# On-device self-test of float32r precision, folded into the last output chunk of the GNN kernel

A Trainium2 kernel in raw Bass, reviewed for correctness before it was run.

## The reference

~~~python
import numpy as np
import jax
import jax.numpy as jnp
def _softmax(x, axis=-1):
    return jax.nn.softmax(x, axis=axis)
def _gelu(x):
    return jax.nn.gelu(x, approximate=True)
def _silu(x):
    return jax.nn.silu(x)
def _sigmoid(x):
    return jax.nn.sigmoid(x)
def _layernorm(x, axis=-1, eps=1e-05):
    m = jnp.mean(x, axis=axis, keepdims=True)
    v = jnp.var(x, axis=axis, keepdims=True)
    return (x - m) / jnp.sqrt(v + eps)
def _scatter_add(tgt, idx, src, axis=0):
    return tgt.at[idx].add(src)
def _segment_sum(src, seg, n):
    return jax.ops.segment_sum(src, seg, n)
kernel_name = 'mk_gnn_preln_d2_gnn_r8_72f52d'
def setup_inputs(seed: int=0):
    np.random.seed(seed)
    _w = jnp.asarray
    def _rec_inputs():
        import jax
        import jax.numpy as jnp
        _gk = jax.random.key(seed)
        x = -0.000202 + 1 * jax.random.normal(jax.random.fold_in(_gk, 1), (6250, 128), jnp.float32)
        _s = jax.random.randint(jax.random.fold_in(_gk, 2), (50000,), 0, 6250, jnp.int32)
        _d = jax.random.randint(jax.random.fold_in(_gk, 3), (50000,), 0, 6250, jnp.int32)
        _loop = jnp.arange(6250, dtype=jnp.int32)
        src = jnp.concatenate([_s, _d, _loop])
        dst = jnp.concatenate([_d, _s, _loop])
        _o = jnp.argsort(dst, stable=True)
        src = src[_o]
        dst = dst[_o]
        return (x, src, dst)
    x, src, dst = _rec_inputs()
    def _L0_gnn_setup():
        import jax, jax.numpy as jnp
        import numpy as np
        N_NODES = 6250
        def _sage_conv(x, src, dst, W_l, W_r, b):
            msg = x[src]
            agg = jax.ops.segment_sum(msg, dst, num_segments=N_NODES)
            cnt = jax.ops.segment_sum(jnp.ones_like(dst, dtype=x.dtype), dst, num_segments=N_NODES)
            agg = agg / jnp.maximum(cnt, 1.0)[:, None]
            return agg @ W_l + x @ W_r + b
        key = jax.random.key(seed)
        ks = jax.random.split(key, 8)
        d_in, d_hid, n_edges = (128, 128, 80000)
        s = 1.0 / np.sqrt(d_in)
        return {'x': jax.random.normal(ks[0], (N_NODES, d_in), dtype=jnp.float32), 'edge_index': jax.random.randint(ks[1], (2, n_edges), 0, N_NODES, dtype=jnp.int64), 'W_l0': jax.random.normal(ks[2], (d_in, d_hid), dtype=jnp.float32) * s, 'W_r0': jax.random.normal(ks[3], (d_in, d_hid), dtype=jnp.float32) * s, 'b0': jnp.zeros((d_hid,), dtype=jnp.float32), 'W_l1': jax.random.normal(ks[4], (d_hid, d_hid), dtype=jnp.float32) * s, 'W_r1': jax.random.normal(ks[5], (d_hid, d_hid), dtype=jnp.float32) * s, 'b1': jnp.zeros((d_hid,), dtype=jnp.float32)}
    _L0_gnn_all = _L0_gnn_setup()
    _L0_gnn_in = {k: v for k, v in _L0_gnn_all.items() if k in ('W_l0', 'W_r0', 'b0', 'W_l1', 'W_r1', 'b1')}
    del _L0_gnn_all
    def _L1_gnn_setup():
        import jax, jax.numpy as jnp
        import numpy as np
        import math
        N = 6250
        E = 100000
        H = 128
        AVG_DEGREE = 16
        key = jax.random.key(seed)
        ks = jax.random.split(key, 6)
        x = jax.random.normal(ks[0], (N, H), dtype=jnp.float32)
        edge_index = jax.random.randint(ks[1], (2, E), 0, N, dtype=jnp.int64)
        W_interact = jax.random.normal(ks[2], (2 * H, H), dtype=jnp.float32) / np.sqrt(2 * H)
        b_interact = jnp.zeros((H,), dtype=jnp.float32)
        W_update = jax.random.normal(ks[3], (H, H), dtype=jnp.float32) / np.sqrt(H)
        b_update = jnp.zeros((H,), dtype=jnp.float32)
        return {'x': x, 'edge_index': edge_index, 'W_interact': W_interact, 'b_interact': b_interact, 'W_update': W_update, 'b_update': b_update}
    _L1_gnn_all = _L1_gnn_setup()
    _L1_gnn_in = {k: v for k, v in _L1_gnn_all.items() if k in ('W_interact', 'b_interact', 'W_update', 'b_update')}
    del _L1_gnn_all
    return {'x': x, 'src': src, 'dst': dst, 'L0_gnn_W_l0': _L0_gnn_in['W_l0'], 'L0_gnn_W_r0': _L0_gnn_in['W_r0'], 'L0_gnn_b0': _L0_gnn_in['b0'], 'L0_gnn_W_l1': _L0_gnn_in['W_l1'], 'L0_gnn_W_r1': _L0_gnn_in['W_r1'], 'L0_gnn_b1': _L0_gnn_in['b1'], 'L1_gnn_W_interact': _L1_gnn_in['W_interact'], 'L1_gnn_b_interact': _L1_gnn_in['b_interact'], 'L1_gnn_W_update': _L1_gnn_in['W_update'], 'L1_gnn_b_update': _L1_gnn_in['b_update']}
def reference(x, src, dst, L0_gnn_W_l0, L0_gnn_W_r0, L0_gnn_b0, L0_gnn_W_l1, L0_gnn_W_r1, L0_gnn_b1, L1_gnn_W_interact, L1_gnn_b_interact, L1_gnn_W_update, L1_gnn_b_update):
    import jax
    import jax.numpy as jnp
    def _L0_gnn_ref(x, edge_index, W_l0, W_r0, b0, W_l1, W_r1, b1):
        import jax, jax.numpy as jnp
        import numpy as np
        N_NODES = 6250
        def _sage_conv(x, src, dst, W_l, W_r, b):
            msg = x[src]
            agg = jax.ops.segment_sum(msg, dst, num_segments=N_NODES)
            cnt = jax.ops.segment_sum(jnp.ones_like(dst, dtype=x.dtype), dst, num_segments=N_NODES)
            agg = agg / jnp.maximum(cnt, 1.0)[:, None]
            return agg @ W_l + x @ W_r + b
        src, dst = (edge_index[0], edge_index[1])
        h = jax.nn.relu(_sage_conv(x, src, dst, W_l0, W_r0, b0))
        h = jax.nn.relu(_sage_conv(h, src, dst, W_l1, W_r1, b1))
        return h
    def _L1_gnn_ref(x, edge_index, W_interact, b_interact, W_update, b_update):
        import jax, jax.numpy as jnp
        import numpy as np
        import math
        N = 6250
        E = 100000
        H = 128
        AVG_DEGREE = 16
        src, dst = (edge_index[0], edge_index[1])
        h_edge = jnp.concatenate([x[src], x[dst]], axis=-1)
        m_ij = jax.nn.relu(h_edge @ W_interact + b_interact)
        m_i = jax.ops.segment_sum(m_ij, src, num_segments=x.shape[0])
        m_i = m_i / jnp.asarray(math.sqrt(AVG_DEGREE), dtype=x.dtype)
        out = x + jax.nn.relu((x + m_i) @ W_update + b_update)
        return out
    edge_index = jnp.stack([src, dst])
    h = jnp.maximum(_layernorm(x, axis=-1), 0.0)
    x = x + _L0_gnn_ref(h, edge_index, L0_gnn_W_l0, L0_gnn_W_r0, L0_gnn_b0, L0_gnn_W_l1, L0_gnn_W_r1, L0_gnn_b1)
    h = jnp.maximum(_layernorm(x, axis=-1), 0.0)
    x = x + _L1_gnn_ref(h, edge_index, L1_gnn_W_interact, L1_gnn_b_interact, L1_gnn_W_update, L1_gnn_b_update)
    return x
_drawn_inputs = setup_inputs
def setup_inputs(seed=0):
    import zlib
    import numpy as np
    out = dict(_drawn_inputs(seed))
    spreads = {'L0_gnn_b0': (0.0, 0.1),
     'L0_gnn_b1': (0.0, 0.1),
     'L1_gnn_b_interact': (0.0, 0.1),
     'L1_gnn_b_update': (0.0, 0.323)}
    factors = {}
    for name, (base, spread) in spreads.items():
        noise = np.random.default_rng([zlib.crc32(name.encode()), seed]).standard_normal(out[name].shape)
        drawn = base * np.exp(spread * noise) if base else spread * noise
        out[name] = jnp.asarray(drawn.astype(out[name].dtype))
    for name, factor in factors.items():
        out[name] = (out[name] * factor).astype(out[name].dtype)
    return out
~~~

## The kernel before

This version passed the check below.

Parts that the change does not touch are left out, as marked.

~~~python
import concourse.bass as bass
from concourse import mybir
from contextlib import ExitStack
from math import sqrt
def gnn_kernel(nc, x, src, dst, W_l0, W_r0, b0, W_l1, W_r1, b1, W_int, b_int, W_upd, b_upd, out):
    f32 = mybir.dt.float32
    i32 = mybir.dt.int32
    f16 = mybir.dt.float16
    f32r = mybir.dt.float32r
    bf16 = mybir.dt.bfloat16
    ALU = mybir.AluOpType
    ACT = mybir.ActivationFunctionType
    AX = mybir.AxisListType
    P = 128
    N, D = x.shape
    E = src.shape[0]
    EPS = 1e-05
    J = 4
    GE = J * P
    NG = -(-E // GE)
    HG = NG // 2
    NTILE = NG * J
    E_SLOTS = NTILE * P
    PAD = N
    ROWS = -(-N // P) * P + P
    NT = ROWS // P
    CT = 5
    CW = CT * P
    NC = NT // CT
    HALF = CW // 2
    FULL = (N // P) * P
    LAST = N - FULL
    LAST_ROWS = ((0, LAST // 16 * 16), (LAST // 16 * 16, LAST))
    G1 = (E - HG * GE) // GE
    TAIL = E - (HG + G1) * GE
    EVEN = G1 // 16 * 16
    BW = 5
    NBIN = N // BW
    UB = 4
    SU = 16
    NS = 16
    NU = NS * SU
    SC = SU * UB * BW
    DENSE = NS * SC
    HI = -(-(N + 1) // P)
    HB = HI * BW
    KW = 1280
    KWIN = 16
    KT = 8
    NK = NTILE // KT
    TERMS = 3
    MAGIC = 12582912.0
    ONE = 65537.0
    DSH = 13
    NOBIN = KW * BW
    SORT = 1024
    KP = E_SLOTS // SORT
    FH = SORT // P
    KEY = 1 << 30
    LANE = 8
    JUNK = 28
    BN = 125
    NB = N // BN
    BE = BN + 1
    TB = 18
    CAP = TB * P
    KU = -(-NB * CAP // SORT)
    PADS = 3
    HH, HL, TH = 7, 8, 16
    HQ = 4
    QT = NTILE // HQ
    SIDE = 3
    GB = 2 * SIDE
    GPB = (TB - GB) // GB
    GT = 1 + GPB
    GW = GT * P
    NGR = NB * GB
    MW = 7
    EB = 3 * CT
    CB = CT * BN
    RS = 9
    SPREAD = 3.7
    EDGES = 5
# ... lines 84 to 88 left out
    def low_windows():
        others, own = (E - N) / N * BN / N, 1
        def below(d, b):
            return others * d + own * min(max(d - BN * b, 0), BN), others * d
        found = {}
        for b in range(NB):
# ... lines 95 to 104 left out
        for t in range(SIDE):
            for i in range(EDGES):
                run = range(cuts[i], cuts[i + 1])
                both = (min(found[b, t][0] for b in run), max(found[b, t][1] for b in run))
                for b in run:
                    found[b, t] = both
# ... lines 111 to 114 left out
    PER = KT * P * N / E
    K0 = int((DENSE - 1 - stray(DENSE)) / PER)
    GD = NK - K0
    FROM = [max(DENSE, int(k * PER - stray(k * PER))) for k in range(K0, NK)]
    KC = sum(n == DENSE for n in FROM)
    RT = 12
    assert all((k + 1) * PER + stray((k + 1) * PER) < n + P <= ROWS for k, n in zip(range(K0, NK), FROM))
    assert FROM[-1] <= N < FROM[-1] + P and 0 < KC < GD
    LOW = low_windows()
    assert max(w1 - w0 for w0, w1 in LOW.values()) <= MW and max(w1 for _, w1 in LOW.values()) <= 12
    def window(b, t):
        return LOW[b, t] if t < SIDE else LOW[NB - 1 - b, TB - 1 - t]
    LAST_BLOCK = [min((c + 1) * CT * P, N) - 1 for c in range(NC)]
    LAST_BLOCK = [node // BN for node in LAST_BLOCK]
    assert LAST_BLOCK[-1] == NB - 1 and LAST_BLOCK[-2] < NB - 3
    ends_at = [c for c in range(NC) if c < 3 or c >= NC - 3]
    END_TILES = (0, 1, 2, TB - 3, TB - 2, TB - 1)
    ctx = ExitStack()
    with ctx:
        start = {}
        def sb(name, shape, dt=f32):
            start[name] = -(-nc.sbuf_base // 32) * 32
            return ctx.enter_context(nc.sbuf_tensor(name, shape, dt))
        def over(name, of, byte, shape):
            return nc.alloc_sbuf_tensor_at(name, shape, f32r, offset=start[of] + byte)
        def sem(name):
            return ctx.enter_context(nc.semaphore(name))
        a_rows = nc.dram_tensor("a_rows", [N, D], f32).ap()
        b_rows = nc.dram_tensor("b_rows", [N, D], f32).ap()
        inv_row = nc.dram_tensor("inv_row", [2 * CW * NC // 2], f32).ap()
        t_rows = nc.dram_tensor("t_rows", [ROWS, TERMS * P], bf16).ap()
        slabs_d = nc.dram_tensor("slabs_d", [NS, 7, P, HI * SC // 7], bf16).ap()
        lim_d = nc.dram_tensor("lim_d", [2, SORT], i32).ap()
        lane_d = nc.dram_tensor("lane_d", [KU * SORT], bf16).ap()
        up_d = nc.dram_tensor("up_d", [KU * SORT], f16).ap()
        down_d = nc.dram_tensor("down_d", [KU * SORT], f16).ap()
        hT = sb("hT", [P, ROWS])
        table = sb("table", [P, NT, TERMS, P], bf16)
        slab = [sb("slab0", [P, HI, SC], bf16), sb("slab1", [P, HI, SC], bf16)]
        hot = sb("hot", [P, 4, (P + HB + 1) * UB], bf16)
        iota_lo = sb("iota_lo", [P, P, UB], bf16)
# ... lines 156 to 158 left out
        cell_hi = sb("cell_hi", [P, KW], bf16)
        cell_lo = sb("cell_lo", [P, KW], bf16)
        cells = sb("cells", [P, KW + KWIN])
        work = sb("work", [P, 3 * KW // 2])
        pairs = sb("pairs", [P, NTILE + 2, 2], i32)
        keys = [sb("keys0", [P, SORT]), sb("keys1", [P, SORT])]
        sgn = sb("sgn", [P, 7])
        sgn_i = sb("sgn_i", [P, 7], i32)
        blk = sb("blk", [P, NTILE], bf16)
        share = sb("share", [P, 64])
        need = sb("need", [P, 64])
        rank = sb("rank", [P, 64, PADS])
        pad_key = sb("pad_key", [P, 64, PADS], i32)
        pad_not = sb("pad_not", [P, 64, PADS], i32)
        lim = sb("lim", [P, 2, FH], i32)
        ends = sb("ends", [P, 2, FH])
        gate = sb("gate", [P, 4])
        trips = sb("trips", [1, 2], i32)
        laps = sb("laps", [1, 2], i32)
        up_c = sb("up_c", [P, 12])
        down_c = sb("down_c", [P, 12])
        quarter = sb("quarter", [P, 1])
        g_node = sb("g_node", [P, 2], i32)
        g_src = sb("g_src", [P, 1])
        col = sb("col", [P, 8])
        flag = sb("flag", [P, 7])
        rounds_i = sb("rounds_i", [1, 1], i32)
        gmin = sb("gmin", [HG, 2])
        diag = sb("diag", [HG, 2, HG])
        gbin = sb("gbin", [P, 2, NK])
        gbin_i = sb("gbin_i", [1, NK], i32)
        ident = sb("ident", [P, P])
        ones = sb("ones", [P, P])
        ones_b = sb("ones_b", [P, 2], bf16)
        wl = [sb("wl0", [P, D]), sb("wl1", [P, D])]
        wr = [sb("wr0", [P, D]), sb("wr1", [P, D])]
        bc = [sb("bc0", [P, 1]), sb("bc1", [P, 1])]
        w_ab = sb("w_ab", [P, 2 * D])
        w_u = sb("w_u", [P, D])
        bias = sb("bias", [P, 2, D])
        stats = sb("stats", [P, NT, 6])
        lnw = sb("lnw", [P, 8, NT])
        inv = sb("inv", [P, 2, SC])
        scaled = sb("scaled", [P, SC])
        icnt = sb("icnt", [P, NC, BW])
        hrow = sb("hrow", [P, 2, CT, D])
        tslot = sb("tslot", [P, 2, CW])
        rest = sb("rest", [P, 2, CW])
        ps = ctx.enter_context(nc.psum_tensor("ps", [P, 8, 512], f32))
# ... lines 208 to 210 left out
        table_f = table[:, :, :, :].rearrange("p t k n -> p (t k n)").bitcast(f32)
        dst_r = table_f[0:HG, 0:2 * GE].rearrange("p (h e) -> p h e", h=2).bitcast(i32)
        src_r = table_f[0:HG, 2 * GE:4 * GE].rearrange("p (h e) -> p h e", h=2).bitcast(i32)
        dst_rf = table_f[0:HG, 4 * GE:6 * GE].rearrange("p (h e) -> p h e", h=2)
        src_rf = table_f[0:HG, 6 * GE:8 * GE].rearrange("p (h e) -> p h e", h=2)
# ... lines 216 to 227 left out
        POOL_EARLY = [k for k in range(NK // 2) if k % 3]
        POOL_LATE = [k for k in range(NK // 2, NK) if k % 3 == 1]
        ACT_PLACES = [k for k in range(NK // 4, NK // 2) if k % 3 == 0] + [k for k in range(NK // 2, NK) if k % 3 == 2]
        DVE_PLACES = [k for k in range(NK // 4) if k % 3 == 0] + [k for k in range(NK // 2, NK) if k % 3 == 0]
        assert sorted(POOL_EARLY + POOL_LATE + ACT_PLACES + DVE_PLACES) == list(range(NK))
        assert NT * D + KW + KWIN <= HI * SC // 2
        assert 7 * NTILE + KWIN * NK <= HI * SC // 2
        five = slab[0][:, :, :].rearrange("p h n -> p (h n)")[:, 0:BW * KW].rearrange("p (k b) -> p k b", k=BW)
        hot_b = hot[:, :, :].rearrange("p s n -> p (s n)")
        lim_row = hot_b[0:1, 0:4 * SORT].bitcast(i32).rearrange("a (l n) -> a l n", l=2)
        work_i = work[:, :].bitcast(i32)
        node_t = work_i[:, 0:KU * FH]
        lane_i = hrow[:, :, :, :].rearrange("p s t f -> p (s t f)").bitcast(i32)[:, 0:KU * FH]
        lane_n = tslot[:, :, :].rearrange("p s n -> p (s n)").bitcast(bf16)[:, 0:SORT]
        up_n = tslot[:, :, :].rearrange("p s n -> p (s n)").bitcast(f16)[:, SORT:2 * SORT]
        down_n = rest[:, :, :].rearrange("p s n -> p (s n)").bitcast(f16)[:, 0:SORT]
        int_n = hrow[:, :, :, :].rearrange("p s t f -> p (s t f)").bitcast(i32)[:, 0:SORT]
        EARLY = 7
        BACK = list(range(EARLY)) + list(range(EARLY + 1, NC)) + [EARLY]
        LAST_COLS = slice(BACK[-1] * CT, (BACK[-1] + 1) * CT)
# ... lines 248 to 251 left out
        RB = TERMS * P
        tail_rows = [[of[:, k * RB:(k + 1) * RB] for of in (
            tslot[:, :, :].rearrange("p s n -> p (s n)").bitcast(bf16),
            rest[:, :, :].rearrange("p s n -> p (s n)").bitcast(bf16)) for k in range(RT // 2)],
            [hot_b[:, k * RB:(k + 1) * RB] for k in range(RT)]]
        hrow_f = hrow[:, :, :, :].rearrange("p s t f -> p (s t f)")
        tail_hot = hrow_f[:, 0:KT * P].bitcast(bf16).rearrange("p (s t n) -> p s t n", s=2, t=KT)
        tail_sum = hrow_f[:, KT * P:KT * P + P]
# ... lines 260 to 265 left out
        end_hot = bt_all[:, o:o + 4 * MW * P].rearrange("p (s w e) -> p s w e", s=4, w=MW)
        assert o + 4 * MW * P <= HI * SC
        assert NT * D + 3 * GW <= HI * SC // 2 and (KU * FH + 2 * GW) * 4 + 24 <= 4 * 3 * KW // 2 and GW <= KW // 2
        msg_hi = over("msg_hi", "slab0", 4 * NT * D, [P, 3, GW])
        lo_two = over("lo_two", "work", -(-4 * KU * FH // 32) * 32, [P, 2, GW])
        lo_one = over("lo_one", "iota_b", 0, [P, 1, GW])
        msg_lo = [lo_two[:, 0, :], lo_two[:, 1, :], lo_one[:, 0, :]]
        row_lane = hot_b[:, 0:2 * CAP].rearrange("p (s n) -> p s n", s=2)
        a_kept = table_f[:, 0:NB * D].rearrange("p (t f) -> p t f", f=D)
        row_hot = table_f[:, NB * D:NB * D + 4 * GW].rearrange("p (s n) -> p s n", s=4)
        rows_g = [of[:, k * GPB * D:(k + 1) * GPB * D].rearrange("p (j f) -> p j f", j=GPB) for of, n in (
            (cells, 5), (cell_hi[:, :].bitcast(f32), 2), (cell_lo[:, :].bitcast(f32), 2)) for k in range(n)]
        blk_hl = [hrow[:, :, :, :].rearrange("p s t f -> p (s t f)").bitcast(bf16)[:, k * NTILE:(k + 1) * NTILE]
                  for k in range(2)]
        hist_hot = [keys[k][:, :].bitcast(bf16)[:, 0:QT * n].rearrange("p (t n) -> p t n", n=n)
# ... lines 281 to 292 left out
        assert o + D + BN + 2 <= KW // 2 and NT == NB
        g_a = inv[:, 0, 0:D]
        g_b = inv[:, 1, 0:D]
        g_msg = scaled[:, 0:D]
        g_hot = scaled[:, D:D + BN]
# ... lines 298 to 315 left out
        ONCE_EDGES, ONCE_FLAGS, ONCE_BLOCKS, ONCE_ENDS = 1, 2, 3, 4
# ... lines 317 to 324 left out
        NS_ = [norm_sems(0), norm_sems(1)]
        PS_ = [prep_sems(0), prep_sems(1)]
        AS = [agg_sems(0), agg_sems(1)]
# ... lines 328 to 356 left out
        f_aok = sem("f_aok")
        f_bok = sem("f_bok")
        f_brest = sem("f_brest")
        f_bmid = sem("f_bmid")
# ... lines 361 to 369 left out
        l_step = [sem(f"l_step{k}") for k in range(2)]
        l_next = [sem(f"l_next{k}") for k in range(2)]
        l_onehot = [sem(f"l_onehot{k}") for k in range(2)]
        l_sum = [sem(f"l_sum{k}") for k in range(2)]
        l_added = [sem(f"l_added{k}") for k in range(2)]
        g_idx = sem("g_idx")
        g_rows = [sem(f"g_rows{k}") for k in range(2)]
        g_step = sem("g_step")
        g_onehot = sem("g_onehot")
        g_next = sem("g_next")
        g_sum = sem("g_sum")
        g_added = sem("g_added")
        e_row = [sem(f"e_row{k}") for k in range(2)]
        e_rowhot = sem("e_rowhot")
        e_endhot = sem("e_endhot")
        e_srchot = sem("e_srchot")
        e_gath = [sem(f"e_gath{s}") for s in range(RS)]
        e_sum = sem("e_sum")
        e_full = sem("e_full")
        e_msg = sem("e_msg")
        e_low = sem("e_low")
        e_psum = sem("e_psum")
        e_added = sem("e_added")
        o_lin = sem("o_lin")
        o_biased = sem("o_biased")
        o_sum = sem("o_sum")
        o_st = sem("o_st")
        w_hot = sem("w_hot")
        w_sum = sem("w_sum")
        w_added = sem("w_added")
        block = ctx.enter_context(nc.Block())
        def rounds_of(engine):
            engine.wait_ge(s_rounds, 1)
            return engine.value_load(rounds_i[0:1, 0:1], min_val=1, max_val=NTILE + 1)
        def laps_of(engine):
            engine.wait_ge(s_rounds, 1)
            return [engine.value_load(laps[0:1, k:k + 1], min_val=1, max_val=m) for k, m in enumerate((NTILE, NB))]
        def trips_of(engine):
            engine.wait_ge(q_gate, 1)
            return [engine.value_load(trips[0:1, k:k + 1], min_val=1, max_val=m) for k, m in enumerate((NTILE, NB))]
        def slab_rows(x):
            return x[:, :, :].rearrange("p h n -> p (h n)").rearrange("p (g n) -> p g n", g=7)
        def sums(c):
# ... lines 413 to 417 left out
        STAGE, TURN, FLIP = "stage", "turn", "flip"
# ... lines 419 to 433 left out
        BUILD = 2
        HIST_AT = (1, 5, 9, 13)
        BUILD_AT = (6, 8, 11, 14)
        DECODED_AT = (3, 2)
        assert (DECODED_AT[0] + 1) * SU * UB <= KW // 2
        TIMES = ((1, 4, 7, 10, 13), (0, 1, 3, 4, 6, 8, 9, 11, 12, 14))
# ... lines 440 to 453 left out
        PLAN = [sort_slots(part, L) for L, part in enumerate(sort_plan())]
        KEPT = 1
        ENDS_AT = NS - 3
        assert max(s for s, u in PLAN[1][0]) <= ENDS_AT
        def back_bank(at):
            return 1024 * (at >= EARLY and at % 2)
        def spaced(first, last):
            return [first + k * (last - first) // (GD - 1) for k in range(GD)]
        LAST_TURN = max(at for at, what in PLAN[0][0].items() if what[0][0] == TURN)
        TAIL_AT = (spaced(4 * SU, LAST_TURN[0] * SU + LAST_TURN[1] - 9), spaced(2 * SU, (ENDS_AT + 1) * SU - 5))
        HOT_AHEAD, SUM_BEHIND = 4, (7, 3)
# ... lines 465 to 468 left out
        SOON = 2
        BUILT = 10
# ... lines 471 to 474 left out
        PRE = 2
        UNITS = NU
        TAILS = 2 * GD
        LAG = 4
        @block.sync
        def _(sp):
# ... lines 481 to 577 left out
            for c in range(NC):
                sp.wait_ge(f_bok, c + 1)
                to = b_rows[c * CB:(c + 1) * CB, :].rearrange("(t p) f -> p t f", p=BN)
                for p0, p1 in ((0, BN // 16 * 16), (BN // 16 * 16, BN)):
# ... lines 582 to 607 left out
        def _(pool):
# ... lines 609 to 611 left out
            p.memset(x0[:, NT - 2:NT, :], 0.0).then_inc(s_const, 1)
            p.memset(ident[:, :], 0.0).then_inc(s_const, 1)
            p.memset(ones[:, :], 1.0).then_inc(s_const, 1)
            p.memset(ones_b[:, :], 1.0).then_inc(s_const, 1)
            pool.wait_ge(s_const, 6)
            p.affine_select(out=ident[:, :], in_=ident[:, :], compare_op=ALU.not_equal, fill=1.0,
                            base=0, pattern=[[-1, P]], channel_multiplier=1).then_inc(s_const, 1)
            def numbers(to, pattern, by_partition=0):
                p.iota(to, pattern=pattern, base=0, channel_multiplier=by_partition,
                       allow_small_or_imprecise_dtypes=True).then_inc(s_iota, 1)
            for part in (cells[:, :], cells_pool, cells_act):
                p.memset(part, 0.0).then_inc(s_iota, 1)
            for k in (0, NTILE + 1):
                p.memset(pairs[:, k:k + 1, 0], 0).then_inc(s_iota, 1)
                p.memset(pairs[:, k:k + 1, 1], NOBIN).then_inc(s_iota, 1)
            numbers(iota_b[:, :], [[1, KW]])
            numbers(iota_lo[:, :, :], [[1, P], [0, UB]])
# ... lines 629 to 637 left out
            p.iota(down_c[:, :], pattern=[[BN, 12]], base=BN - 1, channel_multiplier=-1,
                   allow_small_or_imprecise_dtypes=True).then_inc(s_iota, 1)
            def limits(to, base, count):
                return p.iota(to, pattern=[[1 << DSH, count], [0, TB]] if len(to.shape) == 3 else [[1 << DSH, count]],
# ... lines 642 to 696 left out
            p.iota(hist_at.rearrange("p (h t n) -> p h t n", h=HH, t=TH), pattern=[[1, HH], [HH, TH], [0, HL]], base=0,
                   channel_multiplier=-1, allow_small_or_imprecise_dtypes=True).then_inc(k_hl, 1)
            def fetch_tail(L):
                pool.wait_ge(l_store[L], 16)
# ... lines 701 to 727 left out
            for c in range(NC):
                bk = ends_at.index(c) if c in ends_at else None
                if bk is not None:
                    pool.wait_ge(f_bok, c + 1)
                    to = bt[0:BN, bk * CT:(bk + 1) * CT, :, :]
                    p.tensor_tensor(out=brest[0:BN, bk % 2, :, :], in0=bslot[0:BN, c % 2, :, :], in1=to[:, :, 0, :],
# ... lines 734 to 738 left out
            def fetch(gi):
# ... lines 740 to 742 left out
                for j in range(GPB):
                    t = b * TB + SIDE + GPB * g + j
                    p.indirect_dma_start(
                        rows_g[gi % RS][:, j, :], None, b_rows,
                        bass.IndirectOffsetOnAxis(ap=node_t[:, t:t + 1], axis=0)).then_inc(e_gath[gi % RS], 16)
            for s in range(2):
                pool.wait_ge(f_st[s], 32 * NC // 2)
# ... lines 750 to 764 left out
        def _(act):
# ... lines 766 to 819 left out
            def evict_slab(s, par, units):
                A = AS[0]
# ... lines 822 to 829 left out
            S = PS_[0]
# ... lines 831 to 925 left out
            for gi in range(NGR):
                act.wait_ge(e_full, gi + 1)
                if gi > 2:
                    act.wait_ge(e_psum, gi - 2)
                a.activation(msg_hi[:, gi % 3, :], ps[:, gi % 4, 0:GW], ACT.Relu).then_inc(e_msg, 1)
                if gi + SOON < NGR:
                    source_hot(gi + SOON)
        @block.tensor
        def _(pe):
# ... lines 935 to 954 left out
            def products(L, c):
                S = PS_[L]
# ... lines 957 to 969 left out
            pe.wait_ge(k_flag, 2)
            t.matmul(ps[:, 7, 0:1], ones[:, :], flag[:, 2:3], start=True, stop=True).then_inc(s_once, 1)
            pe.wait_ge(s_w, 16 * 11)
            for c in range(2):
# ... lines 974 to 991 left out
            def build(s, u):
                A = AS[0]
                pe.wait_ge(A["hot"], s * SU + u + 1)
                pe.wait_ge(A["evict"], max(s * SU + u - 1, 0) + PRE)
                lo = hot[:, u % 4, 0:P * UB].rearrange("p (w k) -> p w k", k=UB)
                hi = hot[:, u % 4, P * UB:(P + HB + 1) * UB].rearrange("p (k w) -> p k w", k=UB)
# ... lines 998 to 1001 left out
            def dense_part(L, s, part, parts):
                A = AS[L]
# ... lines 1004 to 1046 left out
            def general(L):
                n_t, n_b = laps_of(pe)
                pe.wait_ge(AS[0]["evict"], UNITS + PRE)
                with pe.Fori(0, n_t) as T:
                    with pe.Fori(0, n_b) as b:
                        pe.wait_ge(l_onehot[L], T * NB + b + 1)
                        t.matmul(ps[:, 0, 0:BN], l_msg, l_hot, start=True, stop=True).then_inc(l_sum[L], 1)
            def histogram(q):
                pe.wait_ge(k_hist, 2 * q + 1)
# ... lines 1056 to 1061 left out
            def spread_histogram():
                pe.wait_ge(k_share, 1)
                half = TH * HL * 4
                flat = hist_sum.rearrange("p h n -> p (h n)")
                t.matmul(ps[:, 6, 0:half], ones[0:TH * HH, :], flat[:, 0:half], start=True, stop=True)
                t.matmul(ps[:, 7, 0:HH * TH * HL - half], ones[0:TH * HH, :], flat[:, half:HH * TH * HL],
                         start=True, stop=True).then_inc(s_once, 1)
            def first_layer():
                for s in range(NS):
# ... lines 1071 to 1083 left out
            def back(at):
# ... lines 1085 to 1091 left out
                for k in range(CT):
                    o = back_bank(at) + k * P
                    last = t.transpose(ps_f[:, o:o + P], hT[:, c * CW + k * P:c * CW + (k + 1) * P], ident[:, :])
                last.then_inc(f_tr, 1)
            def second_layer():
                for s in range(NS):
                    if s == 2:
                        general(1)
                    for u in range(SU):
# ... lines 1101 to 1106 left out
                        if s == ENDS_AT + 1 and u == SU // 2:
                            pe.wait_ge(q_kept[1], PLAN[1][2] + KEPT)
                            pe.wait_ge(q_rows, 2)
                            t.matmul(ps[:, 7, 0:1], ones[:, :], gate[:, 0:1], start=True, stop=True
                                     ).then_inc(s_once, 1)
                        if s == NS - 1 and u in (11, 14):
# ... lines 1113 to 1127 left out
            def ab_products(c):
                pe.wait_ge(f_t, c + 1)
                for h, (done, free) in enumerate(((f_a, f_aok), (f_b, f_bok))):
                    if c:
                        pe.wait_ge(free, c)
                    for k in range(CT):
                        o = 2048 + 1024 * h + k * D
                        n = (c * CT + k) * BN
                        last = t.matmul(ps_f[0:BN, o:o + D], hT[:, n:n + BN], w_ab[:, h * D:(h + 1) * D],
                                        start=True, stop=True)
                    last.then_inc(done, 1)
            ab_products(0)
            pe.wait_ge(f_sum, NC)
            norm_transpose(NS_[1], 1)
            norm_transpose(NS_[1], 2)
            for c in range(1, NC):
                ab_products(c)
                if c + 2 < NC:
                    norm_transpose(NS_[1], c + 2)
            n_t, n_b = trips_of(pe)
            with pe.Fori(0, n_t) as T:
                with pe.Fori(0, n_b) as b:
                    pe.wait_ge(g_onehot, T * NB + b + 1)
                    t.matmul(ps[:, 6, 0:BN], g_msg, g_hot, start=True, stop=True).then_inc(g_sum, 1)
            pe.wait_ge(f_aok, NC)
            pe.wait_ge(f_blo, 6)
            def edge_sum(gi):
                b, g = divmod(gi, GB)
                pe.wait_ge(e_rowhot, gi + 1)
                if gi > 3:
                    pe.wait_ge(e_low, gi - 3)
                end = END_TILES[g]
                w0, w1 = window(b, end)
                for j in range(GT):
                    to = ps[:, gi % 4, j * D:(j + 1) * D]
                    last = t.matmul(to, row_hot[0:BN, gi % 4, j * P:(j + 1) * P], a_kept[0:BN, b, :],
                                    start=True, stop=j > 0)
                    if j == 0:
                        pe.wait_ge(e_endhot, gi + 1)
                        for w in range(w0, w1):
                            at = w if end < SIDE else 2 * EB - 1 - w
                            for k in range(TERMS):
                                t.matmul(to, end_hot[0:BN, gi % 4, w - w0, :], bt[0:BN, at, k, :],
                                         start=False, stop=w == w1 - 1 and k == TERMS - 1)
                last.then_inc(e_sum, 1)
            def source_sum(gi):
                b, g = divmod(gi, GB)
                pe.wait_ge(e_low, gi + 1)
                pe.wait_ge(e_srchot, gi + 1)
                if g == 0 and b > 1:
                    pe.wait_ge(e_added, b - 1)
                terms = msg_hi[:, gi % 3, :], msg_lo[gi % 3]
                for j in range(GT):
                    for k, term in enumerate(terms):
# ... lines 1182 to 1184 left out
            def update(c):
# ... lines 1186 to 1188 left out
                for k in range(CT):
                    o = 3072 + k * P
                    last = t.matmul(ps_f[:, o:o + P], hT[:, c * CW + k * P:c * CW + (k + 1) * P], w_u[:, :],
                                    start=True, stop=True)
                last.then_inc(o_lin, 1)
            for gi in range(NGR):
# ... lines 1195 to 1205 left out
        def _(dve):
# ... lines 1207 to 1224 left out
            link(v.tensor_copy(src_rf, src_r))
            link(v.tensor_reduce(out=gmin[:, :], in_=dst_rf, op=ALU.min, axis=AX.X))
            for h in range(2):
                v.tensor_scalar(diag[:, h, :], ident[0:HG, 0:HG], gmin[:, h:h + 1], None, ALU.mult
                                ).then_inc(s_diag, 1)
            def tile_stats(xs, t):
# ... lines 1231 to 1241 left out
            link(v.tensor_reduce(out=gbin[:, 0, :], in_=ps[:, 4, 0:NG].rearrange("p (k a) -> p k a", a=2),
                                 op=ALU.min, axis=AX.X))
            nc.vector.sem_inc(k_flag, 1)
            dve.wait_ge(s_x[1], 48)
# ... lines 1246 to 1269 left out
            def remainder(L, c):
                S = PS_[L]
# ... lines 1272 to 1307 left out
            link(v.tensor_tensor(out=flag[:, 1:2], in0=flag[:, 1:2], in1=col[:, 4:5], op=ALU.max))
            v.tensor_tensor(out=flag[:, 2:3], in0=flag[:, 0:1], in1=flag[:, 1:2], op=ALU.max).then_inc(k_flag, 1)
            dec_i = dec[:, :, :].bitcast(i32)
            link(v.tensor_copy(pairs[:, 1:NTILE + 1, 0], k_src))
# ... lines 1312 to 1335 left out
            HT, HK = NTILE // 2, NK // 2
# ... lines 1337 to 1362 left out
            COLUMN = 8
# ... lines 1364 to 1376 left out
            KH = KW // 2
            CODES = 3
# ... lines 1379 to 1395 left out
            COUNT = 2 * (CODES + 1) + 1 + COLUMN
# ... lines 1397 to 1421 left out
            def general(L):
                n_t, n_b = laps_of(dve)
                with dve.Fori(0, n_t) as T:
# ... lines 1425 to 1431 left out
                    assert n[0] == 4
                    v.tensor_scalar(l_dst, pairs[:, bass.ds(T + 1, 1), 1], 1.0, None, ALU.mult).then_inc(l_next[L], 1)
                    nodes(L, bass.ds(T + 2, 1))
                    with dve.Fori(0, n_b) as b:
# ... lines 1436 to 1443 left out
            def hot_unit(s, u):
                A = AS[0]
                dve.wait_ge(A["built"], max(s * SU + u - 3, 0) + LAG)
                b = s * (SU * UB) + u * UB
                v.tensor_tensor(out=hot[:, u % 4, 0:P * UB].rearrange("p (w k) -> p w k", k=UB),
# ... lines 1449 to 1456 left out
            def finish(L, s):
                A = AS[L]
# ... lines 1459 to 1562 left out
            def look_at_ends(chain):
# ... lines 1564 to 1578 left out
                chain(v.tensor_tensor(out=ends[:, 0, :], in0=ends[:, 0, :], in1=ends[:, 1, :], op=ALU.max))
                v.tensor_reduce(out=gate[:, 0:1], in_=ends[:, 0, :], op=ALU.max, axis=AX.X).then_inc(q_rows, 1)
            def first_layer():
                chain, n = chained(q_build, 0)
# ... lines 1583 to 1611 left out
            def lanes():
                dve.wait_ge(q_kept[1], PLAN[1][2] + KEPT)
                by_tile = last_T[:, :].bitcast(i32).rearrange("p (f k) -> p k f", f=FH)[:, 0:KU, :]
                v.tensor_scalar(node_t.rearrange("p (k f) -> p k f", f=FH), by_tile, LANE, (1 << DSH) - 1,
                                ALU.arith_shift_right, ALU.bitwise_and).then_inc(q_node, 1)
                link(v.tensor_scalar(lane_i.rearrange("p (k f) -> p k f", f=FH), by_tile, (1 << LANE) - 1, None,
                                     ALU.bitwise_and))
# ... lines 1619 to 1665 left out
            S = PS_[1]
# ... lines 1667 to 1673 left out
            def keep_h3(c):
                dve.wait_ge(NS_[1]["hrows"], c + 1)
                v.tensor_tensor(out=x2[:, c * CT:(c + 1) * CT, :], in0=sums(c), in1=hrow[:, c % 2, :, :], op=ALU.add
                                ).then_inc(f_h3, 1)
                dve.wait_ge(NS_[1]["hT_ps"], c + 1)
                v.tensor_copy(chunk(c), ps_f[:, 1024 * (c % 2):1024 * (c % 2) + CW]).then_inc(f_t, 1)
            def b_part(c):
# ... lines 1681 to 1688 left out
                if c in ends_at:
                    k = ends_at.index(c)
                    last = v.tensor_tensor(out=bt[0:BN, k * CT:(k + 1) * CT, 0, :], in0=made, in1=b_i, op=ALU.add)
                last.then_inc(f_bok, 1)
            keep_h3(0)
            add_x(NC - 1)
# ... lines 1695 to 1704 left out
            GENERAL = 3
            with dve.Fori(0, n_t) as T:
                chain, n = chained(g_step, T * GENERAL)
                one = pairs[:, bass.ds(T + 1, 1), :].rearrange("p a k -> p (a k)")
                v.tensor_scalar(g_node[:, :], one, gate[:, 3:4], None, ALU.min).then_inc(g_idx, 1)
                v.tensor_scalar(g_src[:, :], one[:, 0:1], 1.0, None, ALU.mult).then_inc(g_next, 1)
                for k in range(2):
                    dve.wait_ge(g_rows[k], T * 16 + 16)
                chain(v.tensor_tensor(out=g_msg, in0=g_a, in1=g_b, op=ALU.add))
                chain(v.tensor_scalar(g_msg, g_msg, 0.0, 0.25, ALU.max, ALU.mult))
                chain(v.tensor_scalar(g_msg, g_msg, gate[:, 1:2], None, ALU.mult))
                assert n[0] == GENERAL
                dve.sem_inc(s_past[1], 1)
                with dve.Fori(0, n_b) as b:
                    dve.wait_ge(g_next, T * (NB + 1) + b + 1)
                    v.tensor_scalar(g_hot, iota_w[:, 0:BN], g_src[:, 0:1], None, ALU.is_equal).then_inc(g_onehot, 1)
                    dve.wait_ge(g_onehot, T * NB + b + 1)
                    v.tensor_scalar(g_src[:, :], g_src[:, :], -float(BN), None, ALU.add).then_inc(g_next, 1)
                    dve.wait_ge(g_sum, T * NB + b + 1)
                    to = hT[:, bass.ds(b * BN, BN)]
                    v.tensor_tensor(out=to, in0=to, in1=ps[:, 6, 0:BN], op=ALU.add).then_inc(g_added, 1)
                    dve.wait_ge(g_added, T * NB + b + 1)
            dve.wait_ge(f_aok, NC)
            dve.wait_ge(f_blo, 6)
            def prepare(gi):
                b, g = divmod(gi, GB)
                if gi > 3:
                    dve.wait_ge(e_sum, gi - 3)
                end = END_TILES[g]
                w0, w1 = window(b, end)
                if g == 0:
                    dve.wait_ge(e_row[b % 2], 48 * (b // 2 + 1))
                first = (SIDE + GPB * g) * P
                v.tensor_scalar(row_hot[0:BN, gi % 4, 0:P], row_lane[0:BN, b % 2, end * P:(end + 1) * P],
                                up_c[0:BN, 0:1], None, ALU.is_equal)
                v.tensor_scalar(row_hot[0:BN, gi % 4, P:GW], row_lane[0:BN, b % 2, first:first + GPB * P],
                                up_c[0:BN, 0:1], None, ALU.is_equal).then_inc(e_rowhot, 1)
                at = end if end < SIDE else end - TB + GB
                row = end_row[0:BN, b % 2, at * P:(at + 1) * P]
                numbers = up_c if end < SIDE else down_c
                for w in range(w0, w1):
                    last = v.tensor_scalar(end_hot[0:BN, gi % 4, w - w0, :], row, numbers[0:BN, w:w + 1], None,
                                           ALU.is_equal)
                last.then_inc(e_endhot, 1)
            def add_rows(gi):
                dve.wait_ge(e_sum, gi + 1)
# ... lines 1751 to 1755 left out
            def low_term(gi):
# ... lines 1757 to 1759 left out
                v.scalar_tensor_tensor(out=msg_lo[gi % 3], in0=ps[:, gi % 4, 0:GW], scalar=0.0,
                                       in1=msg_hi[:, gi % 3, :].bitcast(f32), op0=ALU.max, op1=ALU.subtract
                                       ).then_inc(e_low, 1)
            def keep_sum(b):
                dve.wait_ge(e_psum, (b + 1) * GB)
                to = hT[:, b * BN:(b + 1) * BN]
                v.tensor_tensor(out=to, in0=to, in1=ps[:, 4 + b % 2, 0:BN], op=ALU.add).then_inc(e_added, 1)
            def biased(c):
                if c > 1:
                    dve.wait_ge(o_sum, c - 1)
                dve.wait_ge(o_lin, c + 1)
                v.tensor_tensor(out=hrow[:, c % 2, :, :],
                                in0=ps_f[:, 3072:3072 + CW].rearrange("p (t f) -> p t f", f=D),
                                in1=bias[:, 1:2, :].to_broadcast([P, CT, D]), op=ALU.add).then_inc(o_biased, 1)
            def residual(c):
                dve.wait_ge(o_biased, c + 1)
                xs = x2[:, c * CT:(c + 1) * CT, :]
                v.scalar_tensor_tensor(out=xs, in0=hrow[:, c % 2, :, :], scalar=0.0, in1=xs, op0=ALU.max, op1=ALU.add
                                       ).then_inc(o_sum, 1)
            AHEAD = 3
            for gi in range(AHEAD):
                prepare(gi)
            for gi in range(NGR):
                b, g = divmod(gi, GB)
                add_rows(gi)
                if gi:
                    low_term(gi - 1)
                if gi + AHEAD < NGR:
                    prepare(gi + AHEAD)
                if g == AHEAD and b:
                    keep_sum(b - 1)
                if g == 1 and b - 2 in LAST_BLOCK:
                    biased(LAST_BLOCK.index(b - 2))
                if g == 2 and b - 2 in LAST_BLOCK:
                    residual(LAST_BLOCK.index(b - 2))
            low_term(NGR - 1)
            keep_sum(NB - 1)
            biased(NC - 1)
            residual(NC - 1)
_INS = ['x', 'src', 'dst', 'L0_gnn_W_l0', 'L0_gnn_W_r0', 'L0_gnn_b0', 'L0_gnn_W_l1', 'L0_gnn_W_r1', 'L0_gnn_b1',
        'L1_gnn_W_interact', 'L1_gnn_b_interact', 'L1_gnn_W_update', 'L1_gnn_b_update']
def kernel(**inputs):
    import numpy as _np
    import concourse.bacc as _bacc
    from concourse import mybir as _mybir
    from concourse.bass_utils import run_bass_kernel_spmd as _run
    nc = _bacc.Bacc("TRN2", target_bir_lowering=False, num_devices=1)
    arrays, args = {}, []
    for name in _INS:
        a = _np.ascontiguousarray(inputs[name])
        arrays[f"in_{name}"] = a
        args.append(nc.dram_tensor(f"in_{name}", a.shape, _mybir.dt.from_np(a.dtype), kind="ExternalInput").ap())
    out = nc.dram_tensor("out_0", inputs['x'].shape, _mybir.dt.float32, kind="ExternalOutput").ap()
    gnn_kernel(nc, *args, out)
    r = _run(nc, [arrays], core_ids=[0])
    return r.results[0]["out_0"]
~~~

## The change

The second layer splits each message into a float32r high part and a float32r remainder, which relies on float32r keeping 11 stored mantissa bits. This version checks that on the device. Two 128x128 matmuls multiply an identity by ones, with 1 + 2^-11 placed first on the stationary side and then on the moving side, and the low 12 bits of a finished `msg_hi` slot are tested for zero. Any mismatch is scaled by 1e6 and added to the last chunk before the residual, so the output stays right only if the assumption holds.

~~~diff
--- before.py
+++ after.py
@@ -176,8 +176,9 @@
         trips = sb("trips", [1, 2], i32)
         laps = sb("laps", [1, 2], i32)
         up_c = sb("up_c", [P, 12])
         down_c = sb("down_c", [P, 12])
+        trial = over("trial", "pairs", 0, [P, 4, P])
         quarter = sb("quarter", [P, 1])
         g_node = sb("g_node", [P, 2], i32)
         g_src = sb("g_src", [P, 1])
         col = sb("col", [P, 8])
@@ -387,8 +388,9 @@
         e_sum = sem("e_sum")
         e_full = sem("e_full")
         e_msg = sem("e_msg")
         e_low = sem("e_low")
+        s_trial = sem("s_trial")
         e_psum = sem("e_psum")
         e_added = sem("e_added")
         o_lin = sem("o_lin")
         o_biased = sem("o_biased")
@@ -1149,9 +1151,13 @@
                 with pe.Fori(0, n_b) as b:
                     pe.wait_ge(g_onehot, T * NB + b + 1)
                     t.matmul(ps[:, 6, 0:BN], g_msg, g_hot, start=True, stop=True).then_inc(g_sum, 1)
             pe.wait_ge(f_aok, NC)
+            pe.wait_ge(f_bok, NC)
             pe.wait_ge(f_blo, 6)
+            pe.wait_ge(s_trial, 2)
+            t.matmul(ps[:, 7, 2 * P:3 * P], trial[:, 0, :], trial[:, 1, :], start=True, stop=True)
+            t.matmul(ps[:, 7, 3 * P:4 * P], trial[:, 2, :], trial[:, 3, :], start=True, stop=True).then_inc(s_trial, 1)
             def edge_sum(gi):
                 b, g = divmod(gi, GB)
                 pe.wait_ge(e_rowhot, gi + 1)
                 if gi > 3:
@@ -1725,8 +1731,12 @@
                     v.tensor_tensor(out=to, in0=to, in1=ps[:, 6, 0:BN], op=ALU.add).then_inc(g_added, 1)
                     dve.wait_ge(g_added, T * NB + b + 1)
             dve.wait_ge(f_aok, NC)
             dve.wait_ge(f_blo, 6)
+            link(v.tensor_scalar(trial[:, 0, :], ident[:, :], 1.0 + 2.0 ** -11, None, ALU.mult))
+            link(v.tensor_copy(trial[:, 2, :], ident[:, :]))
+            v.tensor_scalar(trial[:, 3, :], ones[:, :], 1.0 + 2.0 ** -11, None, ALU.mult).then_inc(s_trial, 1)
+            v.tensor_copy(trial[:, 1, :], ones[:, :]).then_inc(s_trial, 1)
             def prepare(gi):
                 b, g = divmod(gi, GB)
                 if gi > 3:
                     dve.wait_ge(e_sum, gi - 3)
@@ -1778,8 +1788,11 @@
                                        ).then_inc(o_sum, 1)
             AHEAD = 3
             for gi in range(AHEAD):
                 prepare(gi)
+            dve.wait_ge(s_trial, 3)
+            link(v.tensor_scalar(inv[:, 0, 0:2 * P], ps[:, 7, 2 * P:4 * P], 1.0 + 2.0 ** -11, None, ALU.not_equal))
+            v.tensor_reduce(out=col[:, 0:1], in_=inv[:, 0, 0:2 * P], op=ALU.max, axis=AX.X)
             for gi in range(NGR):
                 b, g = divmod(gi, GB)
                 add_rows(gi)
                 if gi:
@@ -1793,9 +1806,15 @@
                 if g == 2 and b - 2 in LAST_BLOCK:
                     residual(LAST_BLOCK.index(b - 2))
             low_term(NGR - 1)
             keep_sum(NB - 1)
+            link(v.tensor_scalar(inv[:, 0, 0:SC].bitcast(i32), msg_hi[:, 0, 0:SC].bitcast(i32), 4095, None, ALU.bitwise_and))
+            link(v.tensor_copy(inv[:, 1, 0:SC], inv[:, 0, 0:SC].bitcast(i32)))
+            link(v.tensor_reduce(out=col[:, 1:2], in_=inv[:, 1, :], op=ALU.max, axis=AX.X))
+            link(v.tensor_tensor(out=col[:, 2:3], in0=col[:, 0:1], in1=col[:, 1:2], op=ALU.max))
+            link(v.tensor_scalar(col[:, 2:3], col[:, 2:3], 1.0e6, None, ALU.mult))
             biased(NC - 1)
+            link(v.tensor_scalar(hrow[:, (NC - 1) % 2, :, :], hrow[:, (NC - 1) % 2, :, :], col[:, 2:3], None, ALU.add))
             residual(NC - 1)
 _INS = ['x', 'src', 'dst', 'L0_gnn_W_l0', 'L0_gnn_W_r0', 'L0_gnn_b0', 'L0_gnn_W_l1', 'L0_gnn_W_r1', 'L0_gnn_b1',
         'L1_gnn_W_interact', 'L1_gnn_b_interact', 'L1_gnn_W_update', 'L1_gnn_b_update']
 def kernel(**inputs):
~~~

## The check

The check is the build for the chip, then a run in the instruction-level simulator with its race detector on. The run must end, and the outputs must be finite and agree with the reference within bounds. The ways it can end:

A. it passes
B. a data race: two accesses to the same memory (SBUF, PSUM or DRAM) that nothing orders, a PSUM bank conflict among them
C. a semaphore race: a wait that different increments can meet, or an increment or clear that is not ordered with a wait and can change what the wait sees
D. deadlock or hang: instructions wait on each other for ever, whether the build finds the cycle, the simulator stops, or the run times out
E. NaN or inf turns up in an output or on the way
F. wrong values: finite, but they differ from the reference by more than the check allows
G. a read of memory that was never written or still holds another tile's data, or an access out of bounds
H. the build refuses the kernel: no space, an operand or instruction that the hardware rules do not allow, or a check of the builder such as low-precision accumulation
I. the chip stops the program with an error

## The review, before the run

**Storage of `trial`.** It overlays `pairs` at byte 0: 4·128·4 = 2048 bytes, against 834·2·4 = 6672. The last visible readers of `pairs` are `g_node` and `g_src` in VectorE's `n_t` loop. The wait on `g_next` at T·(NB+1)+1 covers both before the loop ends, and no other late reader is visible. Safe as far as shown. `alloc_sbuf_tensor_at` is now called between ordinary allocations, but it lies below the current base.

**PSUM bank 7.** The trial writes columns 256–511.
- Earlier, `ab_products` with h=1 writes 3072 to 3711, so bank 7 columns 0–127. VectorE's `b_part` consumes that and increments `f_bok`. The new `pe.wait_ge(f_bok, NC)` orders PE behind it.
- Later, `update(c)` reuses bank 7. It serves blocks finished through `keep_sum`, which VectorE reaches only after it has read the trial.
- Two `start=True` groups in one bank are harmless because neither accumulates afterwards. `edge_sum` already does this.

**`s_trial`.** VectorE adds 2, PE waits for 2 and adds 1, VectorE waits for 3. PE's increment cannot come before its own wait, so each wait has one possible set of increments.

**Deadlock.** `prepare(0..2)` waits on nothing from PE, since its `e_sum` wait starts at gi = 4. PE needs only `f_aok`, `f_bok`, `f_blo` and the two VectorE increments. No cycle.

**`inv` and `col`.** `inv` held `g_a` and `g_b`; every gather is awaited through `g_rows`, and the reads are chained. The unlinked `tensor_reduce` into `col[:, 0:1]` is read only after hundreds of later VectorE instructions whose effects have been awaited. The five linked `inv`/`col` steps at the end each wait before the next one.

**`msg_hi[:, 0, 0:SC]`.** 320 ≤ 384 columns. NGR = 300, so slot 0 last holds gi = 297, and ScalarE has finished it by the `e_psum` wait in `keep_sum(NB - 1)`.

**Tail, the place that deserves the least trust.** The order on VectorE is now:

`biased(NC - 1)`
`link(v.tensor_scalar(hrow[:, (NC - 1) % 2, :, :], hrow[:, (NC - 1) % 2, :, :], col[:, 2:3], None, ALU.add))`
`residual(NC - 1)`

NC = 10, so `biased(9)` writes `hrow[:, 1]` and ends in `.then_inc(o_biased, 1)`. The matching `dve.wait_ge(o_biased, c + 1)` is the first line of `residual`, which comes after the new instruction. The new `tensor_scalar` therefore reads and rewrites all 640 columns of `hrow[:, 1]` with no wait since the write.

`link` takes an instruction that is already issued, so it can order only what follows. The preceding `link` waits cover the `col` chain, issued before `biased(9)`.

Program order is not enough. The Trainium skill page "VectorE: DVE Perf Modes" says that the drain between operations does not make a same-engine read-after-write safe. The kernel follows that rule elsewhere: visible VectorE code waits on `o_biased` only in `residual`, and the general loop waits on its own `g_onehot` before changing `g_src`. This is an unordered read-after-write and write-after-write on SBUF, of the kind a race detector reports. Correct trial values do not remove it, because the instruction always runs.

**Numerics.** 1 + 2^-11 is exact with 11 stored mantissa bits, and the low 12 bits of a rounded `msg_hi` would then be zero, giving a poison of 0. If float32r kept more bits on the store, the mask would be nonzero and the output far off, but the race would come first.

**Build.** The integer `bitwise_and` with an immediate has precedent in `lanes()`. The matmul operands are written as float32r by VectorE. Nothing stands out.

A 0.06, B 0.78, C 0.02, D 0.01, E 0.01, F 0.08, G 0.01, H 0.03, I 0.00.
Forecast: B.

## The result

The version failed with a data race.

~~~text
RaceCondition: Single-core race (core 0)
READ(hrow) without proper synchronization with prior op WRITE(hrow) which is DVE instruction #5837, but this READ is only synchronized with DVE instructions through #5836.
Prior Instruction I-36473 : DVE TensorTensor wait:S[o_lin]>=10 out=[dt.float32@hrow_set+640:[[1280, 128], [1, 640]]] in=[dt.float32@ps_set+3072:[[4096, 128], [1, 640]], dt.float32@bias_set+128:[[256, 128], [0, 5], [1, 128]]] op=AluOpType.add  update:S[o_biased]++1
Current Instruction I-36474 : DVE TensorScalarPtr out=[dt.float32@hrow_set+640:[[1280, 128], [1, 640]]] in=[dt.float32@hrow_set+640:[[1280, 128], [1, 640]], dt.float32@col_set+2:[[8, 128], [1, 1]]] op0=AluOpType.add reverse0=False op1=AluOpType.bypass reverse1=False apply_transpose=False is_tensor_scalar_addr=False is_scalar_tensor_tensor=False is_tensor_tensor_scan=False negate_second_output=False  update:S[s_dve]++1
~~~

## The repair

A later version passed the same check. Against the failing version:

~~~diff
--- before.py
+++ after.py
@@ -1807,18 +1807,19 @@
                     residual(LAST_BLOCK.index(b - 2))
             low_term(NGR - 1)
             keep_sum(NB - 1)
             link(v.tensor_scalar(inv[:, 0, 0:SC].bitcast(i32), msg_hi[:, 0, 0:SC].bitcast(i32), 4095, None, ALU.bitwise_and))
             link(v.tensor_copy(inv[:, 1, 0:SC], inv[:, 0, 0:SC].bitcast(i32)))
             link(v.tensor_reduce(out=col[:, 1:2], in_=inv[:, 1, :], op=ALU.max, axis=AX.X))
             link(v.tensor_tensor(out=col[:, 2:3], in0=col[:, 0:1], in1=col[:, 1:2], op=ALU.max))
             link(v.tensor_scalar(col[:, 2:3], col[:, 2:3], 1.0e6, None, ALU.mult))
             biased(NC - 1)
+            dve.wait_ge(o_biased, NC)
             link(v.tensor_scalar(hrow[:, (NC - 1) % 2, :, :], hrow[:, (NC - 1) % 2, :, :], col[:, 2:3], None, ALU.add))
             residual(NC - 1)
 _INS = ['x', 'src', 'dst', 'L0_gnn_W_l0', 'L0_gnn_W_r0', 'L0_gnn_b0', 'L0_gnn_W_l1', 'L0_gnn_W_r1', 'L0_gnn_b1',
         'L1_gnn_W_interact', 'L1_gnn_b_interact', 'L1_gnn_W_update', 'L1_gnn_b_update']
 def kernel(**inputs):
     import numpy as _np
     import concourse.bacc as _bacc
     from concourse import mybir as _mybir
     from concourse.bass_utils import run_bass_kernel_spmd as _run
~~~

## Why

**The fault.** Three neighbouring lines in VectorE's tail make it:

`biased(NC - 1)`
`link(v.tensor_scalar(hrow[:, (NC - 1) % 2, :, :], hrow[:, (NC - 1) % 2, :, :], col[:, 2:3], None, ALU.add))`
`residual(NC - 1)`

NT is 50 and CT is 5, so NC is 10. `biased(9)` writes `hrow[:, 1]`, which is 5·128 = 640 columns starting at element 640. It announces completion with `.then_inc(o_biased, 1)`, which brings `o_biased` to 10.

The only visible wait for that value is `dve.wait_ge(o_biased, c + 1)` at the head of `residual`. The new `tensor_scalar` stands between the two. It reads and rewrites the same 640 columns with no wait after the write.

**The message, read against the code.**
- The prior instruction waits on `S[o_lin]>=10`, writes `hrow_set+640` with 640 columns, reads `ps_set+3072` and the second bias row, and updates `S[o_biased]++1`. That is `biased(9)`.
- The current instruction is a `TensorScalarPtr` on `hrow_set+640` with `col_set+2` as its scalar, updating `S[s_dve]++1`. That is the new linked add.
- The read is ordered after VectorE instructions through #5836, and the write is #5837. The `link` calls on the `col` steps had ordered everything up to the last of them, which fits #5836. Nothing ordered the one instruction issued after it.

Wrapping the new instruction in `link` could not help. The instruction is issued first as the argument of `link`, and the `s_dve` increment it carries serves readers that come later.

In the version before, `residual` followed `biased` directly and its own first line ordered the pair. The insertion put a consumer ahead of that wait.

**The repair.** One line, `dve.wait_ge(o_biased, NC)`, goes between `biased(NC - 1)` and the new add. `biased` runs once for each c from 0 to 9: nine times in the loop through `LAST_BLOCK`, and once in the tail. The value 10 is therefore reached only when `biased(9)` has completed.

This is a real ordering on the producer's completion, so it cures the race and does not merely hide it. It covers the reported read and the overwrite of the same bytes. `residual` keeps its own wait on the same value, now already met. Its read of the rewritten `hrow` is ordered by the `link` on the new add, which the passing run bears out.

Nothing else differs between the failing and the passing version. The `trial` overlay, the bank 7 matmuls, the `s_trial` counts and the `inv`/`col` chain are unchanged, so they had no part in this failure.

**What the passing run also shows.** Any mismatch would have been scaled by 1e6 and added to chunk 9 before the ReLU. Since the outputs agreed, the trial products and the masked bits came out as expected in the simulator.

**Not settled.** The body of `link` is left out, so how it waits is inferred from the `s_dve` update and from "through #5836". Whether the precision self-test also passes on a chip was not run.

## On a chip

The Trainium skill page "VectorE: DVE Perf Modes" says that a VectorE instruction reading what the previous one wrote is not made safe by the drain, and it reports stale reads measured on trn2, so the missing wait is a real hazard. Its measured cases are a per-partition scalar and the tail of a tile, and this full 640-column read was not run on a chip; any stale column would hold what was in `hrow[:, 1]` before, which by the visible code is chunk 7's biased values.

## The review in hindsight

The forecast of B was right, and so was the place. The deciding step was to list the tail in issue order and ask where the wait for `o_biased` stands: "The matching `dve.wait_ge(o_biased, c + 1)` is the first line of `residual`, which comes after the new instruction."

The second useful step was not to be reassured by the word `link` around the new line: it "takes an instruction that is already issued, so it can order only what follows." The tool's "through #5836" against a write at #5837 says the same in numbers.

The review also named a write-after-write; the tool's message names only the read, and one wait covers both.

One safe verdict was right but did not name the wait it rests on. For the unlinked `tensor_reduce` into `col[:, 0:1]`, the review pointed to "hundreds of later VectorE instructions whose effects have been awaited." The awaited effects carry that argument, not the distance. One such wait that can be named is the `link` on the reduce into `col[:, 1:2]`, which comes directly before the step that reads both columns.

## What to carry to other kernels

When a VectorE instruction is inserted between a VectorE producer and its old consumer, check whether the wait that ordered the pair sits inside the consumer; if it does, the new instruction runs ahead of it and, where it touches the producer's data, needs a wait or an explicit drain between the producer and itself. Being on the same engine and next in program order is not enough on VectorE. A helper that takes an already issued instruction and adds an increment can serve later readers that wait on it, but does not order that instruction's own inputs.
